# A change to a kernel

A Trainium2 kernel in raw Bass for eight cores. Each change is traced through the code before it is run; then its result is given, and at the end why.

## The inputs

From the reference program:

~~~python
kernel_name = 'mk_prb_d1_jaxref_2048_7b3ef3'
def setup_inputs(seed: int = 0):
    np.random.seed(seed)
    _w = jnp.asarray
    def _L0_attn_setup():
        import jax, jax.numpy as jnp
        import numpy as np
        import math
        HIDDEN = 2048
        HEADS = 16
        HEAD_DIM = HIDDEN // HEADS
        MAX_SEQ = 2048
        BATCH = 2
        SEQ = 2048
        def _rope_tables(seq_len, dim):
            inv_freq = 1.0 / 10000.0 ** (np.arange(0, dim, 2, dtype=np.float32) / dim)
            t = np.arange(seq_len, dtype=np.float32)
            freqs = np.einsum('i,j->ij', t, inv_freq)
            emb = np.concatenate([freqs, freqs], axis=-1)
            return (jnp.asarray(np.cos(emb)), jnp.asarray(np.sin(emb)))
        def _rotate_half(t):
            t1, t2 = (t[..., :t.shape[-1] // 2], t[..., t.shape[-1] // 2:])
            return jnp.concatenate([-t2, t1], axis=-1)
        key = jax.random.key(seed)
        ks = jax.random.split(key, 5)
        s = 1.0 / math.sqrt(HIDDEN)
        x = jax.random.normal(ks[0], (BATCH, SEQ, HIDDEN), dtype=jnp.float32)
        Wq = jax.random.normal(ks[1], (HIDDEN, HIDDEN), dtype=jnp.float32) * s
        Wk = jax.random.normal(ks[2], (HIDDEN, HIDDEN), dtype=jnp.float32) * s
        Wv = jax.random.normal(ks[3], (HIDDEN, HIDDEN), dtype=jnp.float32) * s
        Wo = jax.random.normal(ks[4], (HIDDEN, HIDDEN), dtype=jnp.float32) * s
        return {'x': x, 'Wq': Wq, 'Wk': Wk, 'Wv': Wv, 'Wo': Wo}
    _L0_attn_in = _L0_attn_setup()
    def _L0_ffn_setup():
        import jax, jax.numpy as jnp
        import numpy as np
        B, L, D = (2, 1024, 2048)
        E, K = (8, 2)
        H, HS = (1408, 2816)
        key = jax.random.key(seed)
        ks = jax.random.split(key, 9)
        s = 0.02
        return {'x': jax.random.normal(ks[0], (B, L, D), dtype=jnp.float32), 'gate_w': jax.random.normal(ks[1], (E, D), dtype=jnp.float32) * s, 'w_gate': jax.random.normal(ks[2], (E, D, H), dtype=jnp.float32) * s, 'w_up': jax.random.normal(ks[3], (E, D, H), dtype=jnp.float32) * s, 'w_down': jax.random.normal(ks[4], (E, H, D), dtype=jnp.float32) * s, 'shgate_w': jax.random.normal(ks[5], (D,), dtype=jnp.float32) * s, 'shw_gate': jax.random.normal(ks[6], (D, HS), dtype=jnp.float32) * s, 'shw_up': jax.random.normal(ks[7], (D, HS), dtype=jnp.float32) * s, 'shw_down': jax.random.normal(ks[8], (HS, D), dtype=jnp.float32) * s}
    _L0_ffn_in = _L0_ffn_setup()
    _d = {
        "L0_attn_x": _L0_attn_in["x"],
        "L0_attn_Wq": _L0_attn_in["Wq"],
        "L0_attn_Wk": _L0_attn_in["Wk"],
        "L0_attn_Wv": _L0_attn_in["Wv"],
        "L0_attn_Wo": _L0_attn_in["Wo"],
        "L0_ffn_gate_w": _L0_ffn_in["gate_w"],
        "L0_ffn_w_gate": _L0_ffn_in["w_gate"],
        "L0_ffn_w_up": _L0_ffn_in["w_up"],
        "L0_ffn_w_down": _L0_ffn_in["w_down"],
        "L0_ffn_shgate_w": _L0_ffn_in["shgate_w"],
        "L0_ffn_shw_gate": _L0_ffn_in["shw_gate"],
        "L0_ffn_shw_up": _L0_ffn_in["shw_up"],
        "L0_ffn_shw_down": _L0_ffn_in["shw_down"],
    }
    _x0 = _d["L0_attn_x"]
    _d["L0_attn_x"] = jax.random.normal(jax.random.fold_in(jax.random.key(seed), 1), (8, 2048, 2048), dtype=_x0.dtype)
    del _x0
    return _d
~~~

## The kernel

This version passes the check below. Parts that the changes do not touch are left out, as marked.

~~~python
import math
from contextlib import ExitStack
import numpy as np
import concourse.bass as bass
import concourse.mybir as mybir
from concourse.bass_utils import run_bass_kernel_spmd
F32 = mybir.dt.float32
BF16 = mybir.dt.bfloat16
I32 = mybir.dt.int32
AF = mybir.ActivationFunctionType
ALU = mybir.AluOpType
AX = mybir.AxisListType
S = 2048
D = 2048
DC = 16
TC = 16
NH = 16
QB = 1024
NST = 24
HM = 1408
HMC = 11
HS = 2816
HSC = 22
WROW = DC * HM
BLOCKS = []
# ... lines 26 to 30 left out
NBLK = len(BLOCKS)
NSLOT = 4992
NCHUNK = NSLOT // 128
HCOL = ((0, 512), (512, 1024), (1024, HM))
def ngrp(b):
    return HMC if BLOCKS[b][2] > 1 else 3
B_SHIFT = 24.0
SCALE = 1.0 / math.sqrt(128.0)
LN_EPS = 1e-5
PIH = math.pi / 2.0
def chunk(s):
    q0, cc = (0, s) if s < 8 else (QB, s - 8)
    return q0, cc, max(0, cc * 128 - q0)
def pieces(d0):
    return [(d0, 512), (512, QB)] if d0 < 512 else [(d0, QB)]
def moves(h, s):
    out = []
    if h % 4 == 0 and h < 12:
        for a, j in ((0, 4), (2, 5), (12, 6), (14, 7)):
            if a <= s < a + 2:
                out += [("v", h + j, (s - a) * 2), ("v", h + j, (s - a) * 2 + 1)]
    if h + 2 < NH:
        if 8 <= s < 12:
            out.append(("k", h + 2, s - 8))
        if 16 <= s < 20:
            out.append(("q", h + 2, s - 16))
    return out
def sums(h, s):
    if s in (1, 2) and h > 0:
        return (h - 1, 1, s - 1)
    if s in (9, 10) and h < NH:
        return (h, 0, s - 9)
    return None
def half(h, s):
    if s < 16:
        return (("kq"[s // 8], h + 1, s % 8 // 2), s % 2) if h + 1 < NH else None
    return (("v", h // 4 + 1, (h % 4) * 4 + (s - 16) // 2), s % 2) if h < 12 else None
def turned(h, s):
    if s % 2 and 3 <= s < 19 and h + 1 < NH:
        return ("kq"[(s - 3) // 8], h + 1, (s - 3) % 8 // 2)
    return None
FIRST = (("k", 0), ("q", 0), ("v", 0), ("v", 1), ("v", 2), ("v", 3))
# ... lines 73 to 94 left out
        self.tp = {}
# ... lines 96 to 110 left out
        self.mm = {}
# ... lines 112 to 173 left out
def build_program():
    n = Count()
    tp = n.tp
    nc = bass.Bass("TRN2", target_bir_lowering=False)
    x_d = nc.dram_tensor("x", [S, D], F32, kind="ExternalInput").ap()
    wq_d = nc.dram_tensor("L0_attn_Wq", [D, D], F32, kind="ExternalInput").ap()
    wk_d = nc.dram_tensor("L0_attn_Wk", [D, D], F32, kind="ExternalInput").ap()
    wv_d = nc.dram_tensor("L0_attn_Wv", [D, D], F32, kind="ExternalInput").ap()
    wo_d = nc.dram_tensor("L0_attn_Wo", [D, D], F32, kind="ExternalInput").ap()
    gw_d = nc.dram_tensor("L0_ffn_gate_w", [8, D], F32, kind="ExternalInput").ap()
    wg_d = nc.dram_tensor("L0_ffn_w_gate", [8, D, HM], F32, kind="ExternalInput").ap()
    wu_d = nc.dram_tensor("L0_ffn_w_up", [8, D, HM], F32, kind="ExternalInput").ap()
    wd_d = nc.dram_tensor("L0_ffn_w_down", [8, HM, D], F32, kind="ExternalInput").ap()
    sgw_d = nc.dram_tensor("L0_ffn_shgate_w", [D], F32, kind="ExternalInput").ap()
    swg_d = nc.dram_tensor("L0_ffn_shw_gate", [D, HS], F32, kind="ExternalInput").ap()
    swu_d = nc.dram_tensor("L0_ffn_shw_up", [D, HS], F32, kind="ExternalInput").ap()
    swd_d = nc.dram_tensor("L0_ffn_shw_down", [HS, D], F32, kind="ExternalInput").ap()
    out_d = nc.dram_tensor("out", [S, D], F32, kind="ExternalOutput").ap()
    xn_d = nc.dram_tensor("xn_s", [S, D], BF16, kind="Internal").ap()
    apre_d = nc.dram_tensor("apre_s", [NH, 128, S], BF16, kind="Internal").ap()
    sh_d = nc.dram_tensor("sh_s", [S, D], BF16, kind="Internal").ap()
    tok_d = nc.dram_tensor("tok_s", [NSLOT, 1], I32, kind="Internal").ap()
    y_d = nc.dram_tensor("y_s", [NSLOT, D], BF16, kind="Internal").ap()
    gb_d = nc.dram_tensor("gate_s", [8 * 128, WROW], BF16, kind="Internal").ap()
    ub_d = nc.dram_tensor("up_s", [8 * 128, WROW], BF16, kind="Internal").ap()
    db_d = nc.dram_tensor("down_s", [8 * 128, WROW], BF16, kind="Internal").ap()
    st = ExitStack()
    def sb(name, shape, dtype):
        return st.enter_context(nc.sbuf_tensor(name, shape, dtype))
    def sem(name):
        return st.enter_context(nc.semaphore(name))
    BIG = sb("BIG", [128, 98304], BF16)
    cosT = sb("cosT", [128, 2048], BF16)
    sinS = sb("sinS", [128, 2048], BF16)
# ... lines 208 to 211 left out
    gstage = sb("gstage", [128, 2048], BF16)
# ... lines 213 to 225 left out
    PS_S = st.enter_context(nc.psum_tensor("PS_S", [128, QB], F32))
    PS_V = st.enter_context(nc.psum_tensor("PS_V", [128, QB], F32))
    PF = [st.enter_context(nc.psum_tensor("PF%d" % i, [128, 512], F32)) for i in range(4)]
    PB = [PF[2][:, :], PF[3][:, :], PS_S[:, 0:512], PS_S[:, 512:1024], PS_V[:, 0:512], PS_V[:, 512:1024]]
    PM = [PS_S[:, 0:512], PS_S[:, 512:1024], PS_V[:, 0:512], PS_V[:, 512:1024], PF[0][:, :], PF[1][:, :]]
    def half16(bank):
        return bank.bitcast(BF16)[:, 0:512]
# ... lines 233 to 235 left out
    def ar(a, b):
        return BIG[:, A0 + a:A0 + b]
    def xnt(dc, t0, t1):
        return BIG[:, dc * 2048 + t0: dc * 2048 + t1]
    xnt_3d = BIG[:, 0:32768].rearrange("p (c q) -> p c q", c=16, q=2048)
    WT = {"k": ar(0, 2048), "q": ar(2048, 4096)}
    WvT = ar(4096, 12288)
    WvT_3d = WvT.rearrange("p (c u) -> p c u", c=16, u=512)
    V = [ar(12288, 20480), ar(20480, 28672)]
# ... lines 245 to 265 left out
    def stage(w, j):
        if w != "v":
            return w, j + 1 if j == 0 else j + 2
        if j < 2:
            return j, 1
        if j < 4:
            return "kq"[j - 2], 2
        return j % 2, j // 2
    RT = ar(60416, 63488).bitcast(F32)
    ROFF = {}
# ... lines 276 to 283 left out
    def rv(name):
        o, w = ROFF[name]
        return RT[:, o:o + w]
    def rv3(name):
        return rv(name).rearrange("p (t e) -> p t e", e=8)
# ... lines 289 to 309 left out
    def sh(hc, c0, c1):
        return ar(shoff[hc] + c0, shoff[hc] + c1)
    def sdw(q, hc):
        if q % 2 == 0:
            return sdslot[0][0][:, hc * 512:(hc + 1) * 512]
        if hc < 20:
            return sdslot[1][0][:, hc * 512:(hc + 1) * 512]
        return sdslot[1][1][:, (hc - 20) * 512:(hc - 19) * 512]
    RG = BIG[:, 0:22528]
    RU = ar(20480, 43008)
    RD = ar(43008, 65536)
    xb = BIG[:, 22528:30720]
    xb_3d = xb.rearrange("p (c q) -> p c q", c=16, q=512)
    hT = ar(0, 5632)
    hT_3d = hT.rearrange("p (c q) -> p c q", c=HMC, q=512)
    hrow = ar(9728, 11136)
    yst = [ar(5632, 7680), ar(7680, 9728)]
    xg = [ar(12288 + k * 2048, 14336 + k * 2048) for k in range(4)] + [BIG[:, 30720:32768], cosT[:, :], sinS[:, :],
                                                                       gstage[:, :]]
    won = [BIG[:, k * 2048:(k + 1) * 2048] for k in range(11)] + [ar(12288 + k * 2048, 14336 + k * 2048) for k in range(4)]
    won.append(BIG[:, 22528:24576])
    woT_3d = ar(20480, 53248).rearrange("p (c o) -> p c o", c=16, o=2048)
    apg = [BIG[:, 24576:32768]] + [BIG[:, k * 8192:(k + 1) * 8192] for k in range(3)]
    xsum = [ar(o, o + 4096).bitcast(F32) for o in (0, 4096, 8192, 53248)]
    shl = [ar(12288, 14336), ar(14336, 16384)]
    yg1 = [ar(57344, 59392), ar(59392, 61440)]
    yg2 = [ar(61440, 63488), ar(63488, 65536)]
    const_pool = sem("const_pool")
    const_dve = sem("const_dve")
    const_act = sem("const_act")
    tab = sem("tab")
# ... lines 341 to 366 left out
    ap_st = [sem("ap_st0"), sem("ap_st1")]
# ... lines 368 to 374 left out
    mm = sem("mm")
    bk_ev = [sem("bk_ev%d" % i) for i in range(6)]
    tp_done = sem("tp_done")
    tp_ev = [sem("tp_evD"), sem("tp_evA")]
    sg_ld = [sem("sg_ld0"), sem("sg_ld1")]
    su_ld = [sem("su_ld0"), sem("su_ld1")]
    sd_ld = [sem("sd_ld0"), sem("sd_ld1")]
    sh_st = [sem("sh_st%d" % i) for i in range(8)]
    xg_ld = [sem("xg_ld%d" % i) for i in range(8)]
    rg_ld, ru_ld, rd_ld = sem("rg_ld"), sem("ru_ld"), sem("rd_ld")
    y_st = [sem("y_st0"), sem("y_st1")]
    wo_ld = sem("wo_ld")
    apg_ld = [sem("apg_ld%d" % i) for i in range(4)]
    xs_ld = [sem("xs_ld%d" % i) for i in range(4)]
    sh_ld = [sem("sh_ld0"), sem("sh_ld1")]
    yg_ld = [sem("yg_ld0"), sem("yg_ld1")]
    comb = sem("comb")
    out_st = [sem("out_st%d" % i) for i in range(4)]
    LAST_WO = tp["wo", TC - 1, 3]
    NTAB = 2 + 6 * 11
    RT_MASK, RT_END = 14, 91
    def masks(t):
        return sum(1 for u in range(t % NST + 1) if chunk(u)[1] * 128 >= chunk(u)[0]) + t // NST * 16
    def adds(t):
        return t + 1 + t // NST * 2 + (t % NST >= 7) + (t % NST == 23)
    def nsum(h, qb, i):
        return h * 4 + qb * 2 + i
    def pg_read(eng, key):
        i = n.pg[key]
        eng.wait_ge(pg_ev[i % 6], i // 6 + 1)
    def sg_read(eng, key):
        i = n.sg[key]
        eng.wait_ge(sg_ev[i % 2], i // 2 + 1)
    def hg_read(eng, key):
        i = n.hg[key]
        eng.wait_ge(hg_ev[i % 2], i // 2 + 1)
    def slice_moved(eng, w, j):
        for g in range(4):
            (pg_read if (w, j, g) in n.pg else sg_read)(eng, (w, j, g))
    def slice_read(eng, w, j):
        if (w, j, 3) in n.pg:
            eng.wait_ge(pg_mm, n.pg[w, j, 3] + 1)
        else:
            eng.wait_ge(sg_mm, n.sg[w, j, 3] + 1)
    def slice_place(w, j, g):
        if w == "v":
            return WvT_3d[:, g * 4:(g + 1) * 4, j % 4 * 128:(j % 4 + 1) * 128]
        return WT[w][:, g * 512:(g + 1) * 512]
    def quad(src):
        return src.rearrange("p (c u) -> p c u", c=4, u=128)
    def evicted(eng, g):
        if g % 2:
            eng.wait_ge(tp_ev[1], g // 2 + 1)
            eng.wait_ge(tp_ev[0], g // 2 + 1)
        else:
            eng.wait_ge(tp_ev[0], g // 2 + 1)
            if g:
                eng.wait_ge(tp_ev[1], g // 2)
    def bank(i):
        return PM[i % 6]
    def bank_free(eng, i):
        if i >= 6:
            eng.wait_ge(bk_ev[i % 6], i // 6)
    def bank_read(eng, i):
        eng.wait_ge(bk_ev[i % 6], i // 6 + 1)
    def banks_read(eng, i):
        for j in range(max(0, i - 5), i + 1):
            bank_read(eng, j)
    def moved(b, j):
        if b + 1 == NBLK:
            return []
        t = [tp["x", b + 1, c, g] for c in range(BLOCKS[b + 1][2]) for g in range(4)]
        m = BLOCKS[b][2] * 4
        if m == 4:
            return t if j < 0 else []
        return t[j * len(t) // m:(j + 1) * len(t) // m]
    x_of = {tp["x", b, c, g]: (b, c, g) for b in range(NBLK) for c in range(BLOCKS[b][2]) for g in range(4)}
    def prog_gpsimd(g):
        g.iota(io_j[:], pattern=[[1, 128]], base=0, channel_multiplier=0).then_inc(const_pool, 1)
        g.iota(io_i[:], pattern=[[0, 128]], base=0, channel_multiplier=1).then_inc(const_pool, 1)
        g.dma_start(out=gstage[0:8, :], in_=gw_d).then_inc(gate_ld[0], 16)
        g.dma_start(out=gstage[8:9, :], in_=sgw_d.rearrange("(o d) -> o d", o=1)).then_inc(gate_ld[1], 16)
        def load_w(w, j):
            sl = stage(w, j)[0]
            g.dma_start(out=stg[sl], in_=wsrc[w][j * 128:(j + 1) * 128, :]).then_inc(w_ld[sl], 16)
# ... lines 460 to 469 left out
        L = 1
        while L < S - 1:
            w = min(L, S - 1 - L)
            g.wait_ge(tab, nt)
            g.tensor_scalar(out=rsc[0][0:64, 0:w], in0=cosF[0:64, 1:1 + w], scalar1=cosF[0:64, L:L + 1],
                            scalar2=None, op0=ALU.mult).then_inc(tab, 1)
            g.tensor_scalar(out=rsc[1][0:64, 0:w], in0=sinF[0:64, 1:1 + w], scalar1=sinF[0:64, L:L + 1],
                            scalar2=None, op0=ALU.mult).then_inc(tab, 1)
            g.wait_ge(tab, nt + 2)
            g.tensor_tensor(out=cosF[0:64, L + 1:L + 1 + w], in0=rsc[0][0:64, 0:w],
# ... lines 480 to 523 left out
        def casts_done(i):
            for j in (i - 1, i):
                g.wait_ge(cast[j % 2], 16 * (j // 2 + 1))
# ... lines 527 to 531 left out
        for h in range(NH):
# ... lines 533 to 547 left out
            if h == 14:
# ... lines 549 to 552 left out
                for tc in range(TC):
                    for sl in (slot1, slot2):
                        g.indirect_dma_start(
                            out=tok_d, out_offset=bass.IndirectOffsetOnAxis(ap=sl[:, tc:tc + 1], axis=0),
                            in_=tokid[:, tc:tc + 1], in_offset=None).then_inc(tok_s, 16)
                g.wait_ge(tok_s, 16 * 2 * TC)
                with nc.allow_non_contiguous_dma(reason="one table of 23 KB"):
# ... lines 560 to 565 left out
        def load_sd(q):
            src = swd_d[:, q * 512:(q + 1) * 512].rearrange("(c p) d -> p c d", p=128)
            if q == 0:
                for i in range(2):
                    g.wait_ge(ap_st[i], 16 * NH // 2)
            if q == 1:
                g.wait_ge(mm, n.mm["su", HSC - 1, 3] + 1)
# ... lines 573 to 575 left out
            if q % 2 == 0:
                g.dma_start(out=sdslot[0][0].rearrange("p (c d) -> p c d", d=512), in_=src).then_inc(sd_ld[0], 16)
            else:
                g.dma_start(out=sdslot[1][0].rearrange("p (c d) -> p c d", d=512), in_=src[:, 0:20, :]
# ... lines 580 to 600 left out
        def gather_x(b):
            for c in range(BLOCKS[b][2]):
                k = n.ch[b, c]
                if k >= 8:
                    pb, pc = [p for p in n.ch if n.ch[p] == k - 8][0]
                    g.wait_ge(tp_done, tp["x", pb, pc, 3] + 1)
                t = BLOCKS[b][1] // 128 + c
                g.indirect_dma_start(out=xg[k % 8], out_offset=None, in_=xn_d,
                                     in_offset=bass.IndirectOffsetOnAxis(ap=tix[:, t:t + 1], axis=0)).then_inc(xg_ld[k % 8], 16)
        def load_expert(b, table, dst, s):
            k = BLOCKS[b][0]
            g.indirect_dma_start(out=dst, out_offset=None, in_=table,
                                 in_offset=bass.IndirectOffsetOnAxis(ap=wix[:, k:k + 1], axis=0)).then_inc(s, 16)
# ... lines 614 to 635 left out
        for b in range(1, NBLK):
# ... lines 637 to 640 left out
            g.wait_ge(mm, n.mm["u", b - 1, ngrp(b - 1) - 1] + 1)
            load_expert(b, ub_d, RU, ru_ld)
            g.wait_ge(mm, n.mm["d", b - 1, BLOCKS[b - 1][2] * 4 - 1] + 1)
            load_expert(b, db_d, RD, rd_ld)
        g.wait_ge(mm, n.mm["g", NBLK - 1, HMC - 1] + 1)
        for k in range(TC):
            if k == 15:
                g.wait_ge(mm, n.mm["u", NBLK - 1, HMC - 1] + 1)
            g.dma_start(out=won[k], in_=wo_d[k * 128:(k + 1) * 128, :]).then_inc(wo_ld, 16)
        g.wait_ge(mm, n.mm["d", NBLK - 1, 15] + 1)
        for i in range(2):
            g.wait_ge(y_st[i], 16 * ((NCHUNK + 1 - i) // 2))
        for tc in range(TC):
            if tc >= 2:
                g.wait_ge(comb, 3 * (tc - 2) + 2)
# ... lines 656 to 658 left out
    def prog_sync(s):
# ... lines 660 to 667 left out
        for h in range(NH):
            s.wait_ge(nrm_done, 4 * (h + 1))
            s.dma_start(out=apre_d[h], in_=apre[h % 2]).then_inc(ap_st[h % 2], 16)
        for k in range(4 * TC):
            q, tc = divmod(k, TC)
            bank_read(s, n.mm["sd", q, tc])
            s.dma_start(out=sh_d[tc * 128:(tc + 1) * 128, q * 512:(q + 1) * 512], in_=shst[k % 8]
                        ).then_inc(sh_st[k % 8], 16)
        for b in range(NBLK):
            for c in range(BLOCKS[b][2]):
                k = n.ch[b, c]
                for q in range(4):
                    bank_read(s, n.mm["d", b, c * 4 + q])
                r = BLOCKS[b][1] + c * 128
                s.dma_start(out=y_d[r:r + 128, :], in_=yst[k % 2]).then_inc(y_st[k % 2], 16)
        def load_ap(i):
            s.dma_start(out=apg[i].rearrange("p (c t) -> p c t", c=16),
                        in_=apre_d[:, :, i * 512:(i + 1) * 512].rearrange("c p t -> p c t")).then_inc(apg_ld[i], 16)
        def load_xs(tc):
            s.dma_start(out=xsum[tc % 4], in_=x_d[tc * 128:(tc + 1) * 128, :]).then_inc(xs_ld[tc % 4], 16)
        def load_sh(tc):
            s.dma_start(out=shl[tc % 2], in_=sh_d[tc * 128:(tc + 1) * 128, :]).then_inc(sh_ld[tc % 2], 16)
        for i in range(2):
            s.wait_ge(ap_st[i], 16 * NH // 2)
        s.wait_ge(mm, n.mm["u", NBLK - 1, HMC - 1] + 1)
        load_ap(0)
        for i in range(8):
            s.wait_ge(sh_st[i], 16 * TC // 2)
        s.wait_ge(mm, n.mm["d", NBLK - 1, 15] + 1)
        for tc in range(4):
            load_xs(tc)
        s.wait_ge(tp_done, LAST_WO + 1)
        for tc in range(2):
            load_sh(tc)
        for i in range(1, 4):
            load_ap(i)
        for tc in range(TC):
            for q in range(4):
                bank_read(s, n.mm["o", tc, q])
            s.dma_start(out=out_d[tc * 128:(tc + 1) * 128, :], in_=xsum[tc % 4]).then_inc(out_st[tc % 4], 16)
            if 1 <= tc and tc + 3 < TC:
                s.wait_ge(out_st[(tc - 1) % 4], 16 * ((tc - 1) // 4 + 1))
                load_xs(tc + 3)
# ... lines 711 to 715 left out
    def prog_tensor(t):
        def pg_bank(key):
            i = n.pg[key]
            if i >= 6:
                t.wait_ge(pg_ev[i % 6], i // 6)
            return PB[i % 6]
        def pg_slice(w, j):
            sl, k = stage(w, j)
            t.wait_ge(w_ld[sl], 16 * k)
            for g in range(4):
                b = half16(pg_bank((w, j, g)))
                for i in range(4):
                    m = t.transpose(b[:, i * 128:(i + 1) * 128], stg[sl][:, (g * 4 + i) * 128:(g * 4 + i + 1) * 128],
                                    ident[:])
                m.then_inc(pg_mm, 1)
        def pg_rows(tc):
            t.wait_ge(xn_done, tc + 1)
            for g in range(4):
                b = half16(pg_bank(("ln", tc, g)))
                for i in range(4):
                    m = t.transpose(b[:, i * 128:(i + 1) * 128],
                                    xnsc[tc % 2][:, (g * 4 + i) * 128:(g * 4 + i + 1) * 128], ident[:])
                m.then_inc(pg_mm, 1)
        def pg_rot(w, h, p):
            hg_read(t, (w, h, p))
            t.matmul(pg_bank(("rot", w, h, p)), rotM[:], (raw if w == "k" else rawq)[:, p * 512:(p + 1) * 512],
                     start=True, stop=True).then_inc(pg_mm, 1)
        def product(key, h2=None):
            w, j, p = key
            i = n.hg[key]
# ... lines 746 to 756 left out
        def first_kq(p):
            for tc in range(4 * p, 4 * p + 4):
                for g in range(4):
                    pg_read(t, ("ln", tc, g))
            product(("k", 0, p))
            product(("q", 0, p))
        def first_v(tc):
            for g in range(4):
                pg_read(t, ("ln", tc, g))
            product(("v", 0, tc))
# ... lines 767 to 800 left out
        def sg_bank(key):
            i = n.sg[key]
            if i >= 2:
                t.wait_ge(sg_ev[i % 2], i // 2)
            return PF[2 + i % 2][:, :]
        def scores(k):
            h, s = divmod(k, NST)
            q0, cc, d0 = chunk(s)
            if s == 0:
                t.wait_ge(rope_done, 8 * (h + 1))
            if k:
                t.wait_ge(ex_done, k)
            for a, b in pieces(d0):
                m = t.matmul(PS_S[:, a:b], kT[h % 2][:, cc * 128:(cc + 1) * 128], qT[h % 2][:, q0 + a:q0 + b],
                             start=True, stop=True)
            m.then_inc(sc_done, 1)
# ... lines 817 to 833 left out
        def sum_up(h, qb, i):
            t.wait_ge(add_done, adds(h * NST + (23 if qb else 7)))
            t.matmul(sg_bank(("sum", h, qb, i)), ones_sq[:], accb[:, i * 512:(i + 1) * 512], start=True, stop=True
                     ).then_inc(sg_mm, 1)
# ... lines 838 to 883 left out
        for i in range(2):
            sum_up(NH - 1, 1, i)
        def group6(i, ops):
            bank_free(t, i)
            last = len(ops) - 1
            for k, (w, x) in enumerate(ops):
                m = t.matmul(bank(i)[:, 0:x.shape[1]], w, x, start=(k == 0), stop=(k == last))
            m.then_inc(mm, 1)
        t.wait_ge(ap_done, 2 * NH)
        for i in range(2):
            t.wait_ge(hg_ev[i], len(n.hg) // 2)
# ... lines 895 to 902 left out
        for q in range(4):
            t.wait_ge(sd_ld[q % 2], 16 * (1 + q % 2) * (q // 2 + 1))
            for tc in range(TC):
                group6(n.mm["sd", q, tc], [(sh(hc, tc * 128, (tc + 1) * 128), sdw(q, hc)) for hc in range(HSC)])
        def group(idx, src):
            if idx >= 2:
                t.wait_ge(tp_ev[idx % 2], idx // 2)
            b = half16(PF[2 + idx % 2][:, :])
            for j in range(4):
                m = t.transpose(b[:, j * 128:(j + 1) * 128], src(j), ident[:])
            m.then_inc(tp_done, 1)
        def rows(i):
            b, c, g4 = x_of[i]
            k = n.ch[b, c]
            t.wait_ge(xg_ld[k % 8], 16 * (k // 8 + 1))
            group(i, lambda j: xg[k % 8][:, (g4 * 4 + j) * 128:(g4 * 4 + j + 1) * 128])
# ... lines 919 to 921 left out
        for b in range(NBLK):
# ... lines 923 to 936 left out
            if nch == 1:
                for i in moved(b, -1):
                    rows(i)
                for g in range(3):
                    bank_read(t, n.mm["u", b, g])
                    i = tp["h", b, g]
                    t.wait_ge(tp_ev[i % 2], i // 2)
                    d = half16(PF[2 + i % 2][:, :])
                    for c in range(4 if g < 2 else 3):
                        m = t.transpose(d[:, c * 128:(c + 1) * 128], hrow[:, g * 512 + c * 128:g * 512 + (c + 1) * 128],
                                        ident[:])
                    m.then_inc(tp_done, 1)
                evicted(t, tp["h", b, 2])
            else:
                banks_read(t, n.mm["u", b, HMC - 1])
            for j in range(nch * 4):
                c, q = divmod(j, 4)
                group6(n.mm["d", b, j], [(hT[:, hc * 512 + c * 128:hc * 512 + (c + 1) * 128],
                                          RD[:, hc * D + q * 512:hc * D + (q + 1) * 512]) for hc in range(HMC)])
                for i in moved(b, j):
                    rows(i)
        for k in range(TC):
            t.wait_ge(wo_ld, 16 * TC)
            for g4 in range(4):
                group(tp["wo", k, g4], lambda j: won[k][:, (g4 * 4 + j) * 128:(g4 * 4 + j + 1) * 128])
        evicted(t, LAST_WO)
        for tc in range(TC):
            t.wait_ge(apg_ld[tc // 4], 16)
            for q in range(4):
                a0 = (tc % 4) * 128
                group6(n.mm["o", tc, q], [(apg[tc // 4][:, ic * 512 + a0:ic * 512 + a0 + 128],
                                           woT_3d[:, ic, q * 512:(q + 1) * 512]) for ic in range(DC)])
    def prog_vector(v):
        for i, val in enumerate((-B_SHIFT, LN_EPS, PIH, 0.0)):
            v.memset(cpool[:, i:i + 1], float(val)).then_inc(const_dve, 1)
        v.wait_ge(const_pool, 2)
        v.tensor_tensor(out=ident[:], in0=io_j[:], in1=io_i[:], op=ALU.is_equal).then_inc(const_dve, 1)
        v.tensor_tensor(out=mask128[:], in0=io_j[:], in1=io_i[:], op=ALU.is_ge).then_inc(const_dve, 1)
        v.tensor_tensor(out=tri[:], in0=io_j[:], in1=io_i[:], op=ALU.is_gt).then_inc(const_dve, 1)
        v.tensor_scalar(out=csc[:, 0:128], in0=io_j[:], scalar1=64.0, scalar2=None, op0=ALU.add).then_inc(const_dve, 1)
        v.tensor_scalar(out=csc[:, 128:256], in0=io_j[:], scalar1=-64.0, scalar2=None, op0=ALU.add).then_inc(const_dve, 1)
        v.wait_ge(const_dve, 9)
        v.tensor_tensor(out=csc[:, 256:384], in0=io_i[:], in1=csc[:, 0:128], op=ALU.is_equal).then_inc(const_dve, 1)
# ... lines 980 to 982 left out
        def stats(tc):
            c = tc % 2 * 24
            v.wait_ge(x_ld[tc % 4], 16 * (tc // 4 + 1))
            for b in range(4):
                v.bn_stats(out=lnst[:, c + b * 6:c + (b + 1) * 6], in_=xtile[tc % 4][:, b * 512:(b + 1) * 512]
                           ).then_inc(bn_done, 1)
            v.wait_ge(bn_done, 5 * tc + 4)
            v.bn_aggr(out=lnst[:, 48 + 2 * tc:50 + 2 * tc], in_=lnst[:, c:c + 24]).then_inc(bn_done, 1)
        def nmr(tc):
            v.wait_ge(rstd_done, 2 * tc + 2)
            v.scalar_tensor_tensor(out=lnst[:, 98 + tc:99 + tc], in0=lnst[:, 48 + 2 * tc:49 + 2 * tc], scalar=-1.0,
                                   in1=lnst[:, 82 + tc:83 + tc], op0=ALU.mult, op1=ALU.mult).then_inc(nmr_done, 1)
        def pg_evict(key, dst, src):
            i = n.pg[key]
            v.wait_ge(pg_mm, i + 1)
            v.tensor_copy(out=dst, in_=src).then_inc(pg_ev[i % 6], 1)
        def pg_bank(key):
            return PB[n.pg[key] % 6]
        def pg_slice(w, j):
            for g in (0, 2):
                b = half16(pg_bank((w, j, g)))
                pg_evict((w, j, g), slice_place(w, j, g), quad(b) if w == "v" else b)
        def rope(w, h, p, src, mm_, ev, key, number):
            u = h * 8 + (w == "q") * 4 + p
            if h == 0:
# ... lines 1008 to 1015 left out
            v.wait_ge(mm_, number + 1)
            v.tensor_tensor(out=o, in0=src, in1=sinS[:, c], op=ALU.mult).then_inc(ev, 1)
            v.wait_ge(ev, key)
            v.wait_ge(t1_done, u + 1)
            v.tensor_tensor(out=o, in0=o, in1=t1b[:, c], op=ALU.add).then_inc(rope_done, 1)
        def pg_rot(w, p):
            if w == "k" and p == 0:
                v.wait_ge(rope_ld, 64)
            i = n.pg["rot", w, 0, p]
            rope(w, 0, p, PB[i % 6], pg_mm, pg_ev[i % 6], i // 6 + 1, i)
        def first(tc):
            for g in (0, 2):
                pg_evict(("ln", tc, g), xnt_3d[:, g * 4:(g + 1) * 4, tc * 128:(tc + 1) * 128],
                         quad(half16(pg_bank(("ln", tc, g)))))
            if tc < 6:
                pg_slice(*FIRST[tc])
            if tc in (8, 11, 14):
                pg_rot("k", (tc - 8) // 3)
                pg_rot("q", (tc - 8) // 3)
# ... lines 1035 to 1050 left out
        def rstep(instr):
            nonlocal rd
            rd += 1
            instr.then_inc(rt_dve, 1)
            v.wait_ge(rt_dve, rd)
        def t3(ap):
            return ap.rearrange("p (t e) -> p t e", e=8)
        def over_e(ap):
            return ap.unsqueeze(2).broadcast_to([128, ap.shape[1], 8])
        def over_t(ap, k):
            return ap.unsqueeze(1).broadcast_to([128, k, 8])
        def top(lg, m, mask):
            rstep(v.tensor_reduce(out=m, in_=lg, axis=AX.X, op=ALU.max))
            rstep(v.tensor_tensor(out=r_a, in0=lg, in1=over_e(m), op=ALU.is_ge))
            rstep(v.tensor_tensor(out=r_a, in0=r_a, in1=over_t(rev, TC), op=ALU.mult))
            rstep(v.tensor_reduce(out=r_s, in_=r_a, axis=AX.X, op=ALU.max))
            rstep(v.tensor_tensor(out=mask, in0=r_a, in1=over_e(r_s), op=ALU.is_equal))
# ... lines 1068 to 1095 left out
        def upto_e(src, dst):
            rstep(v.tensor_tensor(out=e8, in0=over_t(src, 8), in1=upto, op=ALU.mult))
            rstep(v.tensor_reduce(out=dst, in_=e8, axis=AX.X, op=ALU.add))
# ... lines 1099 to 1151 left out
        def slots_e():
            rstep(v.tensor_copy(out=pcol, in_=io_i[:, 0:1]))
            for c, o, m in ((c5, 0, 4), (c2, 4, 8), (c1, 12, 8)):
                rstep(v.tensor_tensor(out=e8[:, 0:m, :], in0=over_t(c, m), in1=over_e(io8[:, 0:m]), op=ALU.is_le))
                rstep(v.tensor_reduce(out=tmp8[:, 0:m], in_=e8[:, 0:m, :], axis=AX.X, op=ALU.add))
                rstep(v.tensor_scalar(out=tmp8[:, 0:m], in0=tmp8[:, 0:m], scalar1=7.0, scalar2=128.0, op0=ALU.min,
                                      op1=ALU.mult))
                rstep(v.tensor_scalar(out=wix[:, o:o + m], in0=tmp8[:, 0:m], scalar1=pcol, scalar2=None, op0=ALU.add))
            assert rd == RT_END, rd
        def normed(h, qb, i):
            j = nsum(h, qb, i)
            c = qb * QB + i * 512
            v.wait_ge(ap_done, 2 * h + qb + 1)
            v.wait_ge(rep_done, j + 1)
            v.tensor_tensor(out=apre[h % 2][:, c:c + 512], in0=apre[h % 2][:, c:c + 512], in1=rep[i], op=ALU.mult
                            ).then_inc(nrm_done, 1)
# ... lines 1168 to 1219 left out
        for hc in range(HSC):
            for p in range(4):
                k = hc * 4 + p
                if k == 0:
                    for j in range(2):
                        v.wait_ge(ap_st[j], 16 * NH // 2)
                i = n.mm["su", hc, p]
                bank_read(v, n.mm["sg", hc, p])
# ... lines 1228 to 1230 left out
        for q in range(4):
            for tc in range(TC):
                k = q * TC + tc
                i = n.mm["sd", q, tc]
                if k % 2:
# ... lines 1236 to 1239 left out
                    v.tensor_scalar(out=shst[k % 8], in0=bank(i), scalar1=sgate[:, tc:tc + 1], scalar2=None,
                                    op0=ALU.mult).then_inc(bk_ev[i % 6], 1)
        def evict(idx, dst, src):
            v.wait_ge(tp_done, idx + 1)
            v.tensor_copy(out=dst, in_=src).then_inc(tp_ev[0], 1)
        def rows(i):
            b, c, g4 = x_of[i]
            if i % 2 == 0:
                evict(i, xb_3d[:, g4 * 4:(g4 + 1) * 4, c * 128:(c + 1) * 128],
                      quad(half16(PF[2][:, :])))
        for c in range(BLOCKS[0][2]):
            for g4 in range(4):
                rows(tp["x", 0, c, g4])
        for b in range(NBLK):
            nch = BLOCKS[b][2]
            w = nch * 128
            for k in range(ngrp(b)):
# ... lines 1257 to 1270 left out
            for j in range(nch * 4):
                c, q = divmod(j, 4)
                if j % 2:
                    i = n.mm["d", b, j]
                    k = n.ch[b, c]
                    if k >= 2:
                        v.wait_ge(y_st[k % 2], 16 * (k // 2))
                    v.wait_ge(mm, i + 1)
                    v.tensor_copy(out=yst[k % 2][:, q * 512:(q + 1) * 512], in_=bank(i)).then_inc(bk_ev[i % 6], 1)
                for i in moved(b, j):
                    rows(i)
        for i in range(2):
            v.wait_ge(y_st[i], 16 * ((NCHUNK + 1 - i) // 2))
        for k in range(TC):
            for g4 in range(4):
                i = tp["wo", k, g4]
                if i % 2 == 0:
                    evict(i, woT_3d[:, g4 * 4:(g4 + 1) * 4, k * 128:(k + 1) * 128],
                          quad(half16(PF[2][:, :])))
        for tc in range(TC):
            xt = xsum[tc % 4]
            v.wait_ge(xs_ld[tc % 4], 16 * (tc // 4 + 1))
            v.wait_ge(yg_ld[tc % 2], 32 * (tc // 2 + 1))
            v.scalar_tensor_tensor(out=xt, in0=yg1[tc % 2], scalar=w1[:, tc:tc + 1], in1=xt,
                                   op0=ALU.mult, op1=ALU.add).then_inc(comb, 1)
# ... lines 1296 to 1299 left out
            v.wait_ge(sh_ld[tc % 2], 16 * (tc // 2 + 1))
            v.tensor_tensor(out=xt, in0=xt, in1=shl[tc % 2], op=ALU.add).then_inc(comb, 1)
            v.wait_ge(comb, 3 * tc + 3)
            for q in range(4):
# ... lines 1304 to 1307 left out
    def prog_scalar(s):
# ... lines 1309 to 1315 left out
        def rstd(tc):
            s.wait_ge(bn_done, 5 * tc + 5)
            s.activation(out=lnst[:, 80 + tc % 2:81 + tc % 2], in_=lnst[:, 49 + 2 * tc:50 + 2 * tc], func=AF.Ln,
                         bias=LN_EPS).then_inc(rstd_done, 1)
            s.wait_ge(rstd_done, 2 * tc + 1)
            s.activation(out=lnst[:, 82 + tc:83 + tc], in_=lnst[:, 80 + tc % 2:81 + tc % 2], func=AF.Exp, scale=-0.5
                         ).then_inc(rstd_done, 1)
        def normalize(tc):
            s.wait_ge(nmr_done, tc + 1)
            if tc >= 2:
                s.wait_ge(pg_mm, n.pg["ln", tc - 2, 3] + 1)
                s.wait_ge(xn_st[tc % 2], 16 * (tc // 2))
            s.activation(out=xnsc[tc % 2], in_=xtile[tc % 4], func=AF.Identity, scale=lnst[:, 82 + tc:83 + tc],
                         bias=lnst[:, 98 + tc:99 + tc]).then_inc(xn_done, 1)
        def pg_evict(key, dst, src):
            i = n.pg[key]
            s.wait_ge(pg_mm, i + 1)
            s.copy(out=dst, in_=src).then_inc(pg_ev[i % 6], 1)
        def pg_slice(w, j):
            for g in (1, 3):
                b = half16(PB[n.pg[w, j, g] % 6])
                pg_evict((w, j, g), slice_place(w, j, g), quad(b) if w == "v" else b)
        def hg_evict(key, dst, w=512):
            i = n.hg[key]
            s.wait_ge(hg_mm, i + 1)
            s.activation(out=dst, in_=PF[i % 2][:, 0:w], func=AF.Identity).then_inc(hg_ev[i % 2], 1)
        def raw_piece(w, h, p):
            if h == 0:
# ... lines 1344 to 1357 left out
        def v_tile(G, tc):
            if G == 0 and tc == 8:
                s.wait_ge(xn_done, TC)
            hg_evict(("v", G, tc), V[G % 2][:, tc * 512:(tc + 1) * 512])
        def first(tc):
            for g in (1, 3):
                pg_evict(("ln", tc, g), xnt_3d[:, g * 4:(g + 1) * 4, tc * 128:(tc + 1) * 128],
                         quad(half16(PB[n.pg["ln", tc, g] % 6])))
            if tc < 6:
                pg_slice(*FIRST[tc])
            if tc >= 6:
                v_tile(0, tc - 6)
            if tc in (7, 10, 13):
                raw_piece("k", 0, (tc - 7) // 3)
                raw_piece("q", 0, (tc - 7) // 3)
# ... lines 1373 to 1388 left out
        def exps(k):
            h, st_ = divmod(k, NST)
            d0 = chunk(st_)[2]
            if k >= 3:
                s.wait_ge(pv_done, k - 2)
                s.wait_ge(add_done, adds(k - 3))
            s.wait_ge(sc_done, k + 1)
            s.activation(out=probs[k % 3][:, d0:QB], in_=PS_S[:, d0:QB], func=AF.Exp, scale=SCALE, bias=-B_SHIFT
                         ).then_inc(ex_done, 1)
        def block_out(h, qb):
            s.wait_ge(pv_done, h * NST + (24 if qb else 8))
            if h >= 2 and qb == 0:
                s.wait_ge(ap_st[h % 2], 16 * (h // 2))
            s.activation(out=apre[h % 2][:, qb * QB:(qb + 1) * QB], in_=PS_V[:, :], func=AF.Identity
                         ).then_inc(ap_done, 1)
        def log_sum(h, qb, i):
            j = n.sg["sum", h, qb, i]
            s.wait_ge(sg_mm, j + 1)
            s.activation(out=lnt[i], in_=PF[2 + j % 2][:, :], func=AF.Ln).then_inc(sg_ev[j % 2], 1)
        def reciprocal(h, qb, i):
            k = nsum(h, qb, i)
            sg_read(s, ("sum", h, qb, i))
            if k >= 4:
                s.wait_ge(nrm_done, k - 1)
            elif k >= 2:
                s.wait_ge(nrm_done, k - 1)
            s.activation(out=rep[i], in_=lnt[i], func=AF.Exp, scale=-1.0).then_inc(rep_done, 1)
# ... lines 1416 to 1418 left out
        for k in range(NH * NST):
# ... lines 1420 to 1426 left out
            for w, j, g in moves(h, st_):
                if w != "v" or g % 2:
                    i = n.sg[w, j, g]
                    b = half16(PF[2 + i % 2][:, :])
                    s.wait_ge(sg_mm, i + 1)
                    s.copy(out=slice_place(w, j, g), in_=quad(b) if w == "v" else b).then_inc(sg_ev[i % 2], 1)
            if k and half(*divmod(k - 1, NST)):
                (w, j, p), i = half(*divmod(k - 1, NST))
# ... lines 1435 to 1453 left out
        for hc in range(HSC):
            for p in range(4):
# ... lines 1456 to 1460 left out
                s.activation(out=sgsil[k % 2], in_=bank(i), func=AF.Silu).then_inc(bk_ev[i % 6], 1)
        s.wait_ge(rope_done, 8 * NH)
        s.wait_ge(rt_act, 3)
        for q in range(4):
            for tc in range(TC):
                k = q * TC + tc
                if k % 2 == 0:
# ... lines 1468 to 1471 left out
                    s.activation(out=shst[k % 8], in_=bank(i), func=AF.Identity, scale=sgate[:, tc:tc + 1]
                                 ).then_inc(bk_ev[i % 6], 1)
        def evict(idx, dst, src):
            s.wait_ge(tp_done, idx + 1)
            s.copy(out=dst, in_=src).then_inc(tp_ev[1], 1)
        def rows(i):
            b, c, g4 = x_of[i]
            if i % 2:
                evict(i, xb_3d[:, g4 * 4:(g4 + 1) * 4, c * 128:(c + 1) * 128],
                      quad(half16(PF[3][:, :])))
        for c in range(BLOCKS[0][2]):
            for g4 in range(4):
                rows(tp["x", 0, c, g4])
        for b in range(NBLK):
            nch = BLOCKS[b][2]
            w = nch * 128
            for k in range(ngrp(b)):
# ... lines 1489 to 1501 left out
            for j in range(nch * 4):
                c, q = divmod(j, 4)
                if j % 2 == 0:
                    i = n.mm["d", b, j]
                    k = n.ch[b, c]
                    if k >= 2:
                        s.wait_ge(y_st[k % 2], 16 * (k // 2))
                    s.wait_ge(mm, i + 1)
                    s.activation(out=yst[k % 2][:, q * 512:(q + 1) * 512], in_=bank(i), func=AF.Identity
                                 ).then_inc(bk_ev[i % 6], 1)
                for i in moved(b, j):
                    rows(i)
        for i in range(2):
            s.wait_ge(y_st[i], 16 * ((NCHUNK + 1 - i) // 2))
        for k in range(TC):
            for g4 in range(4):
                i = tp["wo", k, g4]
                if i % 2:
                    evict(i, woT_3d[:, g4 * 4:(g4 + 1) * 4, k * 128:(k + 1) * 128],
                          quad(half16(PF[3][:, :])))
    block = st.enter_context(nc.Block())
    with st:
        block.sync(prog_sync)
        block.tensor(prog_tensor)
        block.vector(prog_vector)
        block.scalar(prog_scalar)
        block.gpsimd(prog_gpsimd)
    return nc
_CACHE = {}
def _get_program():
    if "nc" not in _CACHE:
        _CACHE["nc"] = build_program()
    return _CACHE["nc"]
def kernel(L0_attn_x, L0_attn_Wq, L0_attn_Wk, L0_attn_Wv, L0_attn_Wo,
# ... lines 1536 to 1538 left out
    B = x.shape[0]
# ... lines 1540 to 1559 left out
~~~

## The check

Each version is built for the chip and then run in the instruction-level simulator with its race detector on. The run must end, and the outputs must be finite and agree with the reference within bounds. A version can fail by a data race, a semaphore race, a deadlock, NaN or inf, wrong values, a read of memory that it has not written, or a refusal by the build. The simulator fills memory that was never written with NaN and refuses most reads of bytes that still belong to an earlier tile.

## Change 1, to the kernel above

~~~diff
--- before.py
+++ after.py
@@ -326,12 +326,20 @@
     yst = [ar(5632, 7680), ar(7680, 9728)]
     xg = [ar(12288 + k * 2048, 14336 + k * 2048) for k in range(4)] + [BIG[:, 30720:32768], cosT[:, :], sinS[:, :],
                                                                        gstage[:, :]]
-    won = [BIG[:, k * 2048:(k + 1) * 2048] for k in range(11)] + [ar(12288 + k * 2048, 14336 + k * 2048) for k in range(4)]
-    won.append(BIG[:, 22528:24576])
-    woT_3d = ar(20480, 53248).rearrange("p (c o) -> p c o", c=16, o=2048)
-    apg = [BIG[:, 24576:32768]] + [BIG[:, k * 8192:(k + 1) * 8192] for k in range(3)]
+    won = ([BIG[:, k * 2048:(k + 1) * 2048] for k in range(11)]
+           + [ar(12288 + k * 2048, 14336 + k * 2048) for k in range(4)] + [gstage[:, :]])
     xsum = [ar(o, o + 4096).bitcast(F32) for o in (0, 4096, 8192, 53248)]
-    shl = [ar(12288, 14336), ar(14336, 16384)]
+    shl = [ar(49152, 51200), ar(51200, 53248)]
+    def woT(c, n):
+        a = ar(20480 + c * 2048, 20480 + (c + n) * 2048) if c < 11 else BIG[:, c * 2048:(c + n) * 2048]
+        return a.rearrange("p (c o) -> p c o", o=2048)
+    apg = [None, ar(43008, 47104), BIG[:, 0:8192], BIG[:, 8192:16384], ar(12288, 20480)]
+    def ap_tile(tc, ic):
+        if tc < 2:
+            return (cosT if ic < 8 else sinS)[:, ic % 8 * 256 + tc * 128:ic % 8 * 256 + (tc + 1) * 128]
+        if tc < 4:
+            return apg[1][:, ic * 256 + (tc - 2) * 128:ic * 256 + (tc - 1) * 128]
+        return apg[tc // 4 + 1][:, ic * 512 + tc % 4 * 128:ic * 512 + (tc % 4 + 1) * 128]
     yg1 = [ar(57344, 59392), ar(59392, 61440)]
     yg2 = [ar(61440, 63488), ar(63488, 65536)]
     const_pool = sem("const_pool")
@@ -383,8 +391,8 @@
     xg_ld = [sem("xg_ld%d" % i) for i in range(8)]
     rg_ld, ru_ld, rd_ld = sem("rg_ld"), sem("ru_ld"), sem("rd_ld")
     y_st = [sem("y_st0"), sem("y_st1")]
-    wo_ld = sem("wo_ld")
-    apg_ld = [sem("apg_ld%d" % i) for i in range(4)]
+    wo_ld = [sem("wo_ld%d" % i) for i in range(TC)]
+    apg_ld = [sem("apg_ld%d" % i) for i in range(5)]
     xs_ld = [sem("xs_ld%d" % i) for i in range(4)]
     sh_ld = [sem("sh_ld0"), sem("sh_ld1")]
     yg_ld = [sem("yg_ld0"), sem("yg_ld1")]
@@ -644,9 +652,7 @@
             load_expert(b, db_d, RD, rd_ld)
         g.wait_ge(mm, n.mm["g", NBLK - 1, HMC - 1] + 1)
         for k in range(TC):
-            if k == 15:
-                g.wait_ge(mm, n.mm["u", NBLK - 1, HMC - 1] + 1)
-            g.dma_start(out=won[k], in_=wo_d[k * 128:(k + 1) * 128, :]).then_inc(wo_ld, 16)
+            g.dma_start(out=won[k], in_=wo_d[k * 128:(k + 1) * 128, :]).then_inc(wo_ld[k], 16)
         g.wait_ge(mm, n.mm["d", NBLK - 1, 15] + 1)
         for i in range(2):
             g.wait_ge(y_st[i], 16 * ((NCHUNK + 1 - i) // 2))
@@ -674,6 +680,14 @@
             s.dma_start(out=sh_d[tc * 128:(tc + 1) * 128, q * 512:(q + 1) * 512], in_=shst[k % 8]
                         ).then_inc(sh_st[k % 8], 16)
         for b in range(NBLK):
+            if b == NBLK - 1:
+                for i in range(2):
+                    s.wait_ge(ap_st[i], 16 * NH // 2)
+                s.wait_ge(mm, n.mm["u", NBLK - 1, HMC - 1] + 1)
+                for i, buf in enumerate((cosT, sinS)):
+                    s.dma_start(out=buf[:, :].rearrange("p (c t) -> p c t", c=8),
+                                in_=apre_d[i * 8:(i + 1) * 8, :, 0:256].rearrange("c p t -> p c t")
+                                ).then_inc(apg_ld[0], 16)
             for c in range(BLOCKS[b][2]):
                 k = n.ch[b, c]
                 for q in range(4):
@@ -681,26 +695,28 @@
                 r = BLOCKS[b][1] + c * 128
                 s.dma_start(out=y_d[r:r + 128, :], in_=yst[k % 2]).then_inc(y_st[k % 2], 16)
         def load_ap(i):
+            a, b = (256, 512) if i == 1 else ((i - 1) * 512, i * 512)
             s.dma_start(out=apg[i].rearrange("p (c t) -> p c t", c=16),
-                        in_=apre_d[:, :, i * 512:(i + 1) * 512].rearrange("c p t -> p c t")).then_inc(apg_ld[i], 16)
+                        in_=apre_d[:, :, a:b].rearrange("c p t -> p c t")).then_inc(apg_ld[i], 16)
         def load_xs(tc):
             s.dma_start(out=xsum[tc % 4], in_=x_d[tc * 128:(tc + 1) * 128, :]).then_inc(xs_ld[tc % 4], 16)
         def load_sh(tc):
             s.dma_start(out=shl[tc % 2], in_=sh_d[tc * 128:(tc + 1) * 128, :]).then_inc(sh_ld[tc % 2], 16)
-        for i in range(2):
-            s.wait_ge(ap_st[i], 16 * NH // 2)
-        s.wait_ge(mm, n.mm["u", NBLK - 1, HMC - 1] + 1)
-        load_ap(0)
         for i in range(8):
             s.wait_ge(sh_st[i], 16 * TC // 2)
         s.wait_ge(mm, n.mm["d", NBLK - 1, 15] + 1)
-        for tc in range(4):
-            load_xs(tc)
+        load_xs(0)
+        load_sh(0)
+        load_ap(1)
+        for i in range(2):
+            s.wait_ge(y_st[i], 16 * ((NCHUNK + 1 - i) // 2))
+        load_xs(1)
+        load_sh(1)
         s.wait_ge(tp_done, LAST_WO + 1)
-        for tc in range(2):
-            load_sh(tc)
-        for i in range(1, 4):
+        for i in range(2, 5):
             load_ap(i)
+            if i < 4:
+                load_xs(i)
         for tc in range(TC):
             for q in range(4):
                 bank_read(s, n.mm["o", tc, q])
@@ -955,17 +971,19 @@
                                           RD[:, hc * D + q * 512:hc * D + (q + 1) * 512]) for hc in range(HMC)])
                 for i in moved(b, j):
                     rows(i)
-        for k in range(TC):
-            t.wait_ge(wo_ld, 16 * TC)
-            for g4 in range(4):
-                group(tp["wo", k, g4], lambda j: won[k][:, (g4 * 4 + j) * 128:(g4 * 4 + j + 1) * 128])
+                if b == NBLK - 1:
+                    t.wait_ge(wo_ld[j], 16)
+                    for g4 in range(4):
+                        group(tp["wo", j, g4], lambda i: won[j][:, (g4 * 4 + i) * 128:(g4 * 4 + i + 1) * 128])
         evicted(t, LAST_WO)
         for tc in range(TC):
-            t.wait_ge(apg_ld[tc // 4], 16)
+            if tc < 4:
+                t.wait_ge(apg_ld[tc // 2], 32 if tc < 2 else 16)
+            else:
+                t.wait_ge(apg_ld[tc // 4 + 1], 16)
             for q in range(4):
-                a0 = (tc % 4) * 128
-                group6(n.mm["o", tc, q], [(apg[tc // 4][:, ic * 512 + a0:ic * 512 + a0 + 128],
-                                           woT_3d[:, ic, q * 512:(q + 1) * 512]) for ic in range(DC)])
+                group6(n.mm["o", tc, q], [(ap_tile(tc, ic), woT(ic, 1)[:, 0, q * 512:(q + 1) * 512])
+                                          for ic in range(DC)])
     def prog_vector(v):
         for i, val in enumerate((-B_SHIFT, LN_EPS, PIH, 0.0)):
             v.memset(cpool[:, i:i + 1], float(val)).then_inc(const_dve, 1)
@@ -1247,6 +1265,18 @@
             if i % 2 == 0:
                 evict(i, xb_3d[:, g4 * 4:(g4 + 1) * 4, c * 128:(c + 1) * 128],
                       quad(half16(PF[2][:, :])))
+        def wo_slice(k):
+            for g4 in range(4):
+                i = tp["wo", k, g4]
+                if i % 2 == 0:
+                    src = quad(half16(PF[2][:, :]))
+                    c = slice(k * 128, (k + 1) * 128)
+                    v.wait_ge(tp_done, i + 1)
+                    if g4 == 2:
+                        v.tensor_copy(out=woT(8, 3)[:, :, c], in_=src[:, 0:3, :])
+                        v.tensor_copy(out=woT(11, 1)[:, :, c], in_=src[:, 3:4, :]).then_inc(tp_ev[0], 1)
+                    else:
+                        v.tensor_copy(out=woT(g4 * 4, 4)[:, :, c], in_=src).then_inc(tp_ev[0], 1)
         for c in range(BLOCKS[0][2]):
             for g4 in range(4):
                 rows(tp["x", 0, c, g4])
@@ -1279,14 +1309,8 @@
                     v.tensor_copy(out=yst[k % 2][:, q * 512:(q + 1) * 512], in_=bank(i)).then_inc(bk_ev[i % 6], 1)
                 for i in moved(b, j):
                     rows(i)
-        for i in range(2):
-            v.wait_ge(y_st[i], 16 * ((NCHUNK + 1 - i) // 2))
-        for k in range(TC):
-            for g4 in range(4):
-                i = tp["wo", k, g4]
-                if i % 2 == 0:
-                    evict(i, woT_3d[:, g4 * 4:(g4 + 1) * 4, k * 128:(k + 1) * 128],
-                          quad(half16(PF[2][:, :])))
+                if b == NBLK - 1:
+                    wo_slice(j)
         for tc in range(TC):
             xt = xsum[tc % 4]
             v.wait_ge(xs_ld[tc % 4], 16 * (tc // 4 + 1))
@@ -1479,6 +1503,18 @@
             if i % 2:
                 evict(i, xb_3d[:, g4 * 4:(g4 + 1) * 4, c * 128:(c + 1) * 128],
                       quad(half16(PF[3][:, :])))
+        def wo_slice(k):
+            for g4 in range(4):
+                i = tp["wo", k, g4]
+                if i % 2 == 1:
+                    src = quad(half16(PF[3][:, :]))
+                    c = slice(k * 128, (k + 1) * 128)
+                    s.wait_ge(tp_done, i + 1)
+                    if g4 == 2:
+                        s.copy(out=woT(8, 3)[:, :, c], in_=src[:, 0:3, :])
+                        s.copy(out=woT(11, 1)[:, :, c], in_=src[:, 3:4, :]).then_inc(tp_ev[1], 1)
+                    else:
+                        s.copy(out=woT(g4 * 4, 4)[:, :, c], in_=src).then_inc(tp_ev[1], 1)
         for c in range(BLOCKS[0][2]):
             for g4 in range(4):
                 rows(tp["x", 0, c, g4])
@@ -1511,14 +1547,8 @@
                                  ).then_inc(bk_ev[i % 6], 1)
                 for i in moved(b, j):
                     rows(i)
-        for i in range(2):
-            s.wait_ge(y_st[i], 16 * ((NCHUNK + 1 - i) // 2))
-        for k in range(TC):
-            for g4 in range(4):
-                i = tp["wo", k, g4]
-                if i % 2:
-                    evict(i, woT_3d[:, g4 * 4:(g4 + 1) * 4, k * 128:(k + 1) * 128],
-                          quad(half16(PF[3][:, :])))
+                if b == NBLK - 1:
+                    wo_slice(j)
     block = st.enter_context(nc.Block())
     with st:
         block.sync(prog_sync)
~~~

### Trace

1. The hunks, in order.
- Views: `won[15]` moves to `gstage`; `woT(c, n)` replaces `woT_3d`; `shl` moves to ar(49152,53248); `apg` becomes five entries, with entry 0 held in `cosT`/`sinS`; `ap_tile` is new.
- Semaphores: `wo_ld` becomes 16, `apg_ld` becomes 5.
- gpsimd: the wait on "u" before load 15 goes, and load k increments `wo_ld[k]`.
- sync: two loads into `cosT`/`sinS` come before the last block's stores; the tail is reordered.
- tensor: the Wo transposes move into the last block's down loop; the o product uses the new views.
- vector and scalar: `wo_slice(j)` inside the last down loop; their two `y_st` waits go.

2. Addresses. `RD = ar(43008, 65536)` and BIG is 98304 wide, while `xnt_3d` takes 0:32768, so A0 = 32768 is consistent. RG is BIG 0:22528, xb is 22528:30720, `xg[4]` is 30720:32768, hT is ar 0:5632, yst is 5632:9728, hrow is 9728:11136, `xg[0..3]` are 12288:20480, RU is 20480:43008. `woT(0..10)` is exactly RU (20480+11·2048 = 43008). `woT(11..15)` is BIG 22528:32768, that is xb plus `xg[4]`. The split at `woT(8, 3)`/`woT(11, 1)` falls on that border; `woT(12, 4)` is 24576:32768.

3. May woT be written while RU or xb is still read? The writes wait `v.wait_ge(tp_done, i + 1)` for a wo transpose. The tensor queue issues `group(tp["wo", j, g4], ...)` after d group j, after all g and u matmuls of the last block, and the Trainium skill states that matmuls complete in program order (TensorE page). RU and xb are read only by those g/u products, so the first write, at j = 0, follows them. `xg[4]` was read by x transposes moved during block NBLK-2, earlier still. RD, which d still reads, is no longer touched by woT. Closed.

4. Are the won sources free when loaded? gpsimd waits for `n.mm["g", NBLK - 1, HMC - 1] + 1`. Tiles 0..10 are RG, read by g only. Tiles 11..14 are `xg[0..3]`, and tile 15 is `gstage` = `xg[7]`. With NCHUNK = 39, the last chunks are 35..38, in slots 3, 4, 5, 6; slot 7 last held chunk 31. All x transposes precede g of the last block on the tensor queue, so the removed "u" wait, which guarded xb for the old tile 15, has no remaining object. The F32 to BF16 cast stays on gpsimd, as required.

5. Trip counts and tp indices. The last block has d indices to 15, so nch = 4 and j runs 0..15 = TC. `moved(NBLK-1, j)` returns [], so no x group intervenes and the order of tp numbers is the old one: wo 0,0 … wo 15,3. Within `group`, `t.wait_ge(tp_ev[idx % 2], idx // 2)` needs idx-2 evicted. First trip: wo 0,0 waits for the eviction of the last two x groups, already done. The lambda `lambda i: won[j]...` is consumed inside the call, so late binding does no harm.

6. PSUM. Transposes use PF[2]/PF[3]; d groups use PM, which is PS_S, PS_V, PF[0], PF[1]. No shared bank. Even indices are copied by vector from PF[2], odd by scalar from PF[3]; an odd/even base is irrelevant, because both copies of `wo_slice` handle g4 == 2.

7. Split copy: the first `tensor_copy(out=woT(8, 3)...)` has no increment; only the second has. Can the tensor engine overwrite PF[2], or o read woT, before the first copy ends? Both copies sit on one engine, whose queue the skill calls strict FIFO (PSUM page), and the next op starts only after the pipe empties (VectorE page). They write disjoint bytes and neither reads the other's output, so the stale read-after-write warning does not apply. The second's completion therefore covers the first. The same FIFO statement covers scalar. `tp_ev` still counts one per group. Shapes: [128,3,128] and [128,1,128] on both sides.

8. Deadlock across the loop? Middle trip, j = 6: tensor runs d 6 (bank freed by d 0), then wo 6,0..3, each needing the eviction two back. Scalar evicts d 6 then wo odd; vector does wo even. For c = 1, the `y_st` wait concerns chunk k-2, in the previous block, whose store sync issued before its new waits. At c = 2, the wait is on chunk 0 of the last block; its store needs d 0..3 evicted, all earlier in both queues. Sync's new wait is on `n.mm["u", NBLK - 1, HMC - 1]`, reached without any last-block store. `wo_ld[j]` depends only on g. No cycle appears. Last trip: j = 15 waits `wo_ld[15]`, then `evicted(t, LAST_WO)` covers both parities.

9. `cosT`/`sinS` loads. They were `xg[5]`, `xg[6]`, holding chunks 37 and 38 at the last; their transposes precede u, for which sync waits. `ap_st` is waited at 128 each, 8 stores each. cosT gets heads 0..7, sinS 8..15, 256 columns each: 8·256 = 2048. `ap_tile` reads `ic % 8 * 256 + tc * 128`, the matching place. Two increments of 16 and the wait of 32 agree.

10. Remaining apg. `apg[1]` is 4096 wide = 16·256, columns 256:512 for tc 2, 3; it lies in RD and loads after d 15. Entries 2, 3, 4 load 512:1024, 1024:1536, 1536:2048; `tc // 4 + 1` maps tc 4, 8, 12 to 2, 3, 4. They overwrite won 0..7 and won 11..14 after `tp_done` LAST_WO+1. `BIG[8192:16384]` stays below woT's 22528.

11. xsum and shl. `xsum[0]` is in hT, free after d 15, and below yst at 5632. `xsum[1]` (4096:8192) and `xsum[2]` (8192:12288) overlap yst; both load after the moved `y_st` waits, (40-i)//2 = 20 and 19 stores. The removed vector/scalar waits guarded nothing else printed: vector next writes xt after `xs_ld`. `xsum[3]`, `shl` and the yg tiles lie at 49152 and above in disjoint RD pieces. `xsum[2]` and `xsum[3]` are loaded once each by `if i < 4`; load_xs(4) follows at tc = 1 as before.

12. Semaphores grow by 16. Lines 341 to 374 are partly left out, so the total cannot be formed; the printed ones number roughly 75.

13. Weighing. No fault was found. The riskiest access is the woT write into RU and xb beside the d products, closed by `v.wait_ge(tp_done, i + 1)` behind in-order u matmuls. Next comes the unsignalled first half of the split copy, closed by the engine's FIFO. Forecast: the version should pass, with some doubt left for unseen lines.

Verdict before the run: it passes the check (chance of passing: 88 in 100).

### Result

The version passed the check. It also gave the right result on a Trainium2 chip.

## Why change 1 passed

A near version failed with a data race:

~~~text
PsumBankConflict: PSUM bank conflict (core 0): DVE READ(PF2) and the earlier PE WRITE(PF2) both use PSUM bank 6, partitions 0-31, and nothing orders them: the earlier instruction is PE instruction #17222 and engine DVE is only synchronized with PE instructions through #17218.
Prior Instruction I-21425 :  PE Matmult out=[dt.bfloat16@PF2_set+384:[[1024, 128], [1, 128]]] in=[dt.bfloat16@ident_set:[[128, 128], [1, 128]], dt.bfloat16@BIG_set+896:[[98304, 128], [1, 128]]] start_tensor_calc=True stop_tensor_calc=True is_transpose=True tile_size=(128, 128) tile_position=(0, 0)  update:S[tp_done]++1
[cut]
~~~

From that version to this one:

~~~diff
--- before.py
+++ after.py
@@ -1266,4 +1266,16 @@
                 evict(i, xb_3d[:, g4 * 4:(g4 + 1) * 4, c * 128:(c + 1) * 128],
                       quad(half16(PF[2][:, :])))
+        def wo_slice(k):
+            for g4 in range(4):
+                i = tp["wo", k, g4]
+                if i % 2 == 0:
+                    src = quad(half16(PF[2][:, :]))
+                    c = slice(k * 128, (k + 1) * 128)
+                    v.wait_ge(tp_done, i + 1)
+                    if g4 == 2:
+                        v.tensor_copy(out=woT(8, 3)[:, :, c], in_=src[:, 0:3, :])
+                        v.tensor_copy(out=woT(11, 1)[:, :, c], in_=src[:, 3:4, :]).then_inc(tp_ev[0], 1)
+                    else:
+                        v.tensor_copy(out=woT(g4 * 4, 4)[:, :, c], in_=src).then_inc(tp_ev[0], 1)
         for c in range(BLOCKS[0][2]):
             for g4 in range(4):
@@ -1299,10 +1311,5 @@
                     rows(i)
                 if b == NBLK - 1:
-                    evict(tp["wo", j, 0], woT(0, 4)[:, :, j * 128:(j + 1) * 128], quad(half16(PF[2][:, :])))
-                    i = tp["wo", j, 2]
-                    v.wait_ge(tp_done, i + 1)
-                    src = quad(half16(PF[2][:, :]))
-                    v.tensor_copy(out=woT(8, 3)[:, :, j * 128:(j + 1) * 128], in_=src[:, 0:3, :])
-                    v.tensor_copy(out=woT(11, 1)[:, :, j * 128:(j + 1) * 128], in_=src[:, 3:4, :]).then_inc(tp_ev[0], 1)
+                    wo_slice(j)
         for tc in range(TC):
             xt = xsum[tc % 4]
@@ -1497,4 +1504,16 @@
                 evict(i, xb_3d[:, g4 * 4:(g4 + 1) * 4, c * 128:(c + 1) * 128],
                       quad(half16(PF[3][:, :])))
+        def wo_slice(k):
+            for g4 in range(4):
+                i = tp["wo", k, g4]
+                if i % 2 == 1:
+                    src = quad(half16(PF[3][:, :]))
+                    c = slice(k * 128, (k + 1) * 128)
+                    s.wait_ge(tp_done, i + 1)
+                    if g4 == 2:
+                        s.copy(out=woT(8, 3)[:, :, c], in_=src[:, 0:3, :])
+                        s.copy(out=woT(11, 1)[:, :, c], in_=src[:, 3:4, :]).then_inc(tp_ev[1], 1)
+                    else:
+                        s.copy(out=woT(g4 * 4, 4)[:, :, c], in_=src).then_inc(tp_ev[1], 1)
         for c in range(BLOCKS[0][2]):
             for g4 in range(4):
@@ -1530,7 +1549,5 @@
                     rows(i)
                 if b == NBLK - 1:
-                    for g4 in (1, 3):
-                        evict(tp["wo", j, g4], woT(g4 * 4, 4)[:, :, j * 128:(j + 1) * 128],
-                              quad(half16(PF[3][:, :])))
+                    wo_slice(j)
     block = st.enter_context(nc.Block())
     with st:
~~~

The easiest place to break is which PSUM bank each Wo eviction reads. `group` writes `PF[2 + idx % 2]`, so the bank follows the parity of the group number, not of `g4`.

The message shows that the Wo numbers start odd. The PE instruction reads `BIG_set+896`, which is the last 128 columns of `won[0]` for `g4` = 1 (512 + 3·128), and writes PF2. So `tp["wo", 0, 1]` is even and `tp["wo", 0, 0]` is odd.

The near version fixed the choice by `g4`: vector took 0 and 2 from `PF[2]`, scalar took 1 and 3 from `PF[3]`. Its vector wait for group 0 reaches PE #17218, four transposes before #17222. Nothing therefore orders the read of PF2 against PE filling PF2 with group 1. The DVE instruction is not printed, but the only vector read of PF2 that waits for group 0 and no further is the `evict(tp["wo", j, 0], ...)` at j = 0.

In the passing version `if i % 2 == 0:` in vector and `if i % 2 == 1:` in scalar select by number, so the `tp_done` wait and the bank name the same group. With an odd start, vector takes `g4` 1 and 3, and scalar takes 0 and 2, including the split copy. That an unordered access of two engines to one bank in the same partition quadrant (here bank 6, partitions 0-31) fails is the message's rule; the PSUM page says the hardware raises a collision error when two engines access the same bank × quadrant at once.

The trace in hindsight. Step 6 decided it: the bank goes by index parity and "an odd/even base is irrelevant, because both copies of `wo_slice` handle g4 == 2".

Step 5 is false in "waits for the eviction of the last two x groups": `t.wait_ge(tp_ev[idx % 2], idx // 2)` covers only groups of its own parity, so of the last two it covers idx-2 alone. Step 7 is false in "the next op starts only after the pipe empties": the VectorE page adds that a next op that is not held starts earlier.

Step 7's vector split never runs here, since the odd base gives `g4` = 2 to scalar. The chunk slots in steps 4 and 9 rested on the left-out numbering in `n.ch`. The result settles the doubt over semaphore count and unseen lines for this build.

To carry over. When transposes that alternate between two PSUM banks by a running group number are evicted by two engines, check that the bank each engine reads goes by the parity of the number it waits for and not by the loop index, since the first number may be odd.
